# A change to a kernel

A Trainium2 kernel in raw Bass. Each change is traced through the code before it is run; then its result is given, and at the end why.

## The inputs

The reference program's inputs, by name, type and shape:

~~~text
L0_attn_x: float32 [2, 1024, 512]
L0_attn_Wu: float32 [512, 512]
L0_attn_bu: float32 [512]
L0_attn_Wv: float32 [512, 512]
L0_attn_bv: float32 [512]
L0_attn_Wg1: float32 [128, 512]
L0_attn_bg1: float32 [128]
L0_attn_Wg2: float32 [512, 128]
L0_attn_bg2: float32 [512]
L0_attn_conv_w: float32 [512, 1, 3]
L0_attn_conv_b: float32 [512]
L0_ffn_gate_weight: float32 [8, 512]
L0_ffn_wi: float32 [8, 512, 2048]
L0_ffn_wo: float32 [8, 2048, 512]
~~~

## The kernel

This version passes the check below. Parts that the changes do not touch are left out, as marked.

~~~python
from contextlib import ExitStack
import concourse.bass as bass
from concourse import mybir
ALU = mybir.AluOpType
ACT = mybir.ActivationFunctionType
F32 = mybir.dt.float32
F32R = mybir.dt.float32r
BF16 = mybir.dt.bfloat16
I32 = mybir.dt.int32
AX_X = mybir.AxisListType.X
P = 128
BATCH, SEQ, D = 2, 1024, 512
T = BATCH * SEQ
TILES = T // P
DC = D // P
E, INTER = 8, 2048
CAP = 320
SLOTS = E * CAP
PARTS = [(0, 128), (128, 128), (256, 64)]
WIDTHS = range(240, CAP + 1, 16)
GROUP = 4
GROUPS = TILES // GROUP
GT = GROUP * P
UNIT = 512
UNITS = INTER // UNIT
PAIRS = INTER // 512
HALF = 256
STEPS = INTER // HALF
ICS = HALF // P
DH = D // 4
ROW = D + 4
W_COL, STD_COL, MEAN_COL, TOKEN_COL = range(D, ROW)
EPS = 1e-5
KB = 1024
GATE0, BU0, BV0, BG20, CB0, BG10, CW0, SMALL = 0, 32, 36, 40, 44, 48, 49, 64
def build_kernel(nc, x, wuT, wvT, wg1T, wg2T, small_in, wi, wo, out):
    x_tiles = x.rearrange("b (n p) d -> p (b n) d", p=P)
    out_tiles = out[0:T, :].rearrange("(n p) d -> p n d", p=P)
    disp = nc.dram_tensor("disp", [SLOTS + T, ROW], F32, kind="Internal").ap()
    x1 = nc.dram_tensor("x1", [T + SLOTS, D], F32, kind="Internal").ap()
    with ExitStack() as ctx:
        base = (nc.sbuf_base + 31) // 32 * 32
        top = [base]
        def at(name, shape, dt, offset):
            return nc.alloc_sbuf_tensor_at(name, shape, dt, offset=offset)
        def size(shape, dt):
            n = 2 if dt is BF16 else 4
            for s in shape[1:]:
                n *= s
            return (n + 31) // 32 * 32
        def put(name, shape, dt):
            t = at(name, shape, dt, top[0])
            top[0] += size(shape, dt)
            return t
# ... lines 55 to 75 left out
        to_row = put("to_row", [P, TILES], I32)
        taken = put("taken", [P, E + 1], I32)
        slot_rows = put("slot_rows", [P, SLOTS // P], F32)
        res_row = put("res_row", [P, len(PARTS)], I32)
# ... lines 80 to 130 left out
        before = put("before", [P, GROUPS + 1, E], BF16)
        so_far = put("so_far", [P, E], F32)
        assert max(top[0], ffn_top) <= nc.sbuf_usable_end, (top[0], ffn_top, nc.sbuf_usable_end)
        acc = [ctx.enter_context(nc.psum_tensor(f"acc{k}", [P, 512], F32)) for k in range(4)]
        psH = [ctx.enter_context(nc.psum_tensor(f"psH{k}", [P, 512], F32)) for k in range(2)]
        psT = [ctx.enter_context(nc.psum_tensor(f"psT{k}", [P, 512], F32)) for k in range(2)]
# ... lines 137 to 139 left out
        def sem(name):
            return ctx.enter_context(nc.semaphore(name))
        class Layer:
            def __init__(self, n):
# ... lines 144 to 166 left out
                self.wi_hi = sem(f"wi_hi{n}")
                self.wi_lo = sem(f"wi_lo{n}")
                self.wo_hi = sem(f"wo_hi{n}")
                self.wo_lo = sem(f"wo_lo{n}")
# ... lines 171 to 175 left out
                self.acc_done = sem(f"acc_done{n}")
                self.eoT_done = sem(f"eoT_done{n}")
                self.dtok_in = sem(f"dtok_in{n}")
                self.tokT_done = sem(f"tokT_done{n}")
                self.dt_hi = sem(f"dt_hi{n}")
                self.dt_lo = sem(f"dt_lo{n}")
                self.outT_done = sem(f"outT_done{n}")
                self.rows_set = sem(f"rows_set{n}")
                self.meta = sem(f"meta{n}")
                self.may_send = sem(f"may_send{n}")
                self.xr_done = sem(f"xr_done{n}")
                self.out_dve = sem(f"out_dve{n}")
                self.kept = sem(f"kept{n}")
                self.res_out = sem(f"res_out{n}")
# ... lines 190 to 198 left out
        g_lo = sem("g_lo")
        pool_const = sem("pool_const")
        dve_const = sem("dve_const")
        zero_out = sem("zero_out")
        dve_seq = sem("dve_seq")
        pad_set = sem("pad_set")
        x1_tile = [sem(f"x1_tile{j}") for j in range(GROUP)]
        x1_in = [sem(f"x1_in{g}") for g in range(1, GROUPS)]
# ... lines 207 to 233 left out
        TURNED = (acc[0], acc[1], psH[1], psH[0])
        HELD = [(2, psH[1]), (0, psT[0]), (1, psT[1])]
        RING = 1 + 3 * DC
        def i_gate(g, c):
            return 1 + RING * g + 3 * c
        def i_u(g, c):
            return i_gate(g, c) + 1
        def i_v(g, c):
            return i_gate(g, c) + (3 if c == DC - 1 and g < GROUPS - 1 else 2)
        def i_h(g):
            return i_u(g - 1, DC - 1) + 1 if g else 0
        def convT(g, c):
            return xn[:, GROUP * g + c, 0:D]
        @block.sync
        def _(sp):
# ... lines 249 to 259 left out
            def load_wi(s, e, u, k):
                sp.dma_start(raw_wi[k][:, :, :],
                             wi[bass.ds(e, 1), :, u * UNIT:(u + 1) * UNIT]
                             .rearrange("a (c p) i -> p (a c) i", p=P)).then_inc(s.wi_in[k], 16)
            def load_wo(s, e, u, k):
                sp.dma_start(raw_wo[k][:, :, :],
                             wo[bass.ds(e, 1), u * UNIT:(u + 1) * UNIT, :]
                             .rearrange("a (c p) d -> p (a c) d", p=P)).then_inc(s.wo_in[k], 16)
            def load_tokens(s, e):
                sp.dma_start(dtok[:, 0:2, :], disp[bass.ds(e * CAP, 256), :]
                             .rearrange("(c p) d -> p c d", p=P)).then_inc(s.dtok_in, 16)
                sp.dma_start(dtok[0:64, 2, :], disp[bass.ds(e * CAP + 256, 64), :]).then_inc(s.dtok_in, 16)
            for n, s in enumerate(layers):
                if n == 1:
# ... lines 274 to 285 left out
                if n == 1:
                    q = slice((GROUPS - 1) * GROUP, TILES)
                    sp.dma_start(out_tiles[:, q, :], xt[:, q, :]).then_inc(s.kept, 16)
                def next_tokens(e, following, s=s):
                    sp.wait_ge(s.tokT_done, DC * e + DC)
                    sp.wait_ge(s.xr_done, 3 * e + 3)
                    sp.wait_ge(s.meta, 4 * e + 4)
                    load_tokens(s, following)
                def ahead(e, k, s=s):
                    if k == 2:
                        next_tokens(e, e + 1)
                    done = e * STEPS + 2 * (k + 1)
                    sp.wait_ge(s.wi_lo, done)
                    load_wi(s, e + (k + 2) // UNITS, (k + 2) % UNITS, k % 2)
                    sp.wait_ge(s.wo_lo, done)
                    load_wo(s, e + (k + 2) // UNITS, (k + 2) % UNITS, k % 2)
                for k in range(UNITS):
                    ahead(0, k)
                    if n == 0:
                        q = slice(k * T // UNITS, (k + 1) * T // UNITS)
                        sp.dma_start(x1[q, :], x.rearrange("b l d -> (b l) d")[q, :]).then_inc(s.kept, 16)
                if n == 0:
                    sp.wait_ge(s.xn_done, GROUPS)
                    sp.wait_ge(s.xn_done0, 1)
                    sp.dma_start(raw_u[0][:, :, :], wuT.rearrange("(c p) r -> p c r", p=P)).then_inc(w_raw_in, 16)
                    sp.dma_start(raw_u[1][:, :, :], wvT.rearrange("(c p) r -> p c r", p=P)).then_inc(w_raw_in, 16)
                    sp.dma_start(raw_g1[:, :, :], wg1T.rearrange("(c p) r -> p c r", p=P)).then_inc(w_raw_in, 16)
                    sp.dma_start(raw_g2[:, :], wg2T).then_inc(w_raw_in, 16)
                with sp.Fori(1, E - 1) as e:
                    for k in range(UNITS):
                        ahead(e, k)
                for k in range(UNITS - 2):
                    ahead(E - 1, k)
                next_tokens(E - 1, 0)
                if n == 0:
                    sp.wait_ge(uv_lo, 2 * DC)
                    sp.wait_ge(g_lo, 2)
                    sp.wait_ge(s.res_out, 48 * E)
                    x1_tiles = x1[0:T, :].rearrange("(n p) d -> p n d", p=P)
                    for j in range(GROUP):
                        sp.dma_start(xt[:, j, :], x1_tiles[:, j, :]).then_inc(x1_tile[j], 16)
                    for g in range(1, GROUPS):
                        q = slice(g * GROUP, (g + 1) * GROUP)
                        sp.dma_start(xt[:, q, :], x1_tiles[:, q, :]).then_inc(x1_in[g - 1], 16)
            sp.wait_ge(layers[1].res_out, 48 * E)
        @block.gpsimd
        def _(pool):
            pool.memset(ident[:, :], 0.0).then_inc(pool_const, 1)
            pool.memset(tri[:, :], 1.0).then_inc(pool_const, 1)
            pool.memset(ones[:, :], 1.0).then_inc(pool_const, 1)
            pool.memset(expo[:, :], -0.5).then_inc(pool_const, 1)
            pool.wait_ge(pool_const, 4)
            pool.affine_select(out=ident[:, :], in_=ident[:, :], compare_op=ALU.not_equal, fill=1.0,
                               base=0, pattern=[[-1, P]], channel_multiplier=1).then_inc(pool_const, 1)
            pool.affine_select(out=tri[:, :], in_=tri[:, :], compare_op=ALU.is_ge, fill=0.0,
                               base=0, pattern=[[1, P]], channel_multiplier=-1).then_inc(pool_const, 1)
            pool.iota(desc[:, :, :], [[-1, E], [0, GROUP]], base=E, channel_multiplier=0,
                      allow_small_or_imprecise_dtypes=True).then_inc(pool_const, 1)
            pool.iota(slot0[:, :, :], [[CAP, E], [0, GROUP]], base=-1, channel_multiplier=0,
                      allow_small_or_imprecise_dtypes=True).then_inc(pool_const, 1)
            pool.iota(spare[:, :], [[P, TILES]], base=SLOTS, channel_multiplier=1,
                      allow_small_or_imprecise_dtypes=True).then_inc(pool_const, 1)
            pool.iota(slot_rows[:, :], [[1, SLOTS // P]], base=T, channel_multiplier=SLOTS // P,
                      allow_small_or_imprecise_dtypes=True).then_inc(pool_const, 1)
            def power(g, var_sem, rstd_sem):
                pool.wait_ge(var_sem, g + 1)
                q = slice(g * GROUP, (g + 1) * GROUP)
                pool.tensor_tensor(rstd[:, q], var[:, q], expo[:, q], ALU.pow).then_inc(rstd_sem, 1)
                pool.wait_ge(rstd_sem, 2 * g + 1)
                pool.tensor_tensor(shift[:, q], neg_mean[:, q], rstd[:, q], ALU.mult).then_inc(rstd_sem, 1)
            def columns(g, s):
                pool.wait_ge(s.rstd_done, 2 * g + 2)
                q = slice(g * GROUP, (g + 1) * GROUP)
                pool.tensor_tensor(xn[:, q, STD_COL], var[:, q], rstd[:, q], ALU.mult).then_inc(s.cols_done, 1)
                pool.tensor_copy(xn[:, q, MEAN_COL], mv[:, q, 0]).then_inc(s.cols_done, 1)
            def scatter(g, s):
                pool.wait_ge(s.rows_done, g + 1)
                pool.wait_ge(s.xn_done, g + 1)
                if g == 0 and n == 0:
                    pool.wait_ge(s.xn_done0, 1)
                pool.wait_ge(s.slots_set, 1)
                pool.wait_ge(s.rows_set, 16)
                pool.wait_ge(s.cols_done, 2 * g + 2)
                if s is layers[0] and g == 0:
                    pool.wait_ge(zero_out, 64)
                for t in range(g * GROUP, (g + 1) * GROUP):
                    pool.indirect_dma_start(disp[:, :], bass.IndirectOffsetOnAxis(ap=to_row[:, t:t + 1], axis=0),
                                            xn[:, t, :], None).then_inc(s.scattered, 16)
            def set_rows(s):
                pool.dma_start(disp[0:SLOTS, TOKEN_COL].rearrange("(p r) -> p r", p=P),
                               slot_rows[:, :], allow_slow_non_contiguous=True).then_inc(s.rows_set, 16)
            s0 = layers[0]
            for n, s in enumerate(layers):
                pool.sem_inc(s.eotok_free, 1)
                pool.iota(xn[:, :, TOKEN_COL], [[P, TILES]], base=0, channel_multiplier=1,
                          allow_small_or_imprecise_dtypes=True).then_inc(s.slots_set, 1)
                if n == 0:
                    pool.wait_ge(pool_const, 10)
                else:
                    pool.wait_ge(s0.dtok_in, 32 * (E + 1))
                set_rows(s)
                if n == 0:
                    for g in range(GROUPS):
                        power(g, s.var_done, s.rstd_done)
                        columns(g, s)
                    for g in range(GROUPS):
                        scatter(g, s)
                else:
                    pool.wait_ge(n_var, 1)
                    for c in (0, SEQ + 1):
                        pool.memset(xT[:, :, c:c + 1], 0.0).then_inc(n_pad, 1)
                    power(0, n_var, n_rstd)
                    for g in range(GROUPS + 2):
                        if g + 1 < GROUPS:
                            power(g + 1, n_var, n_rstd)
                        if g >= 2:
                            power(g - 2, s.var_done, s.rstd_done)
                            columns(g - 2, s)
                    for g in range(GROUPS):
                        scatter(g, s)
                target = (x1, out)[n]
                def expert(e, s=s, target=target):
                    pool.wait_ge(s.meta, 4 * e + 4)
                    pool.wait_ge(s.kept, 16 * (UNITS if s is s0 else GROUPS))
                    for i, (k, _) in enumerate(HELD):
                        m = PARTS[k][1]
                        pool.wait_ge(s.out_dve, 3 + 3 * e + i + 1)
                        pool.sem_inc(s.may_send, 1)
                        pool.indirect_dma_start(target[:, :],
                                                bass.IndirectOffsetOnAxis(ap=res_row[0:m, k:k + 1], axis=0),
                                                eotok[0:m, k, :], None).then_inc(s.res_out, 16)
                    pool.wait_ge(s.res_out, 48 * e + 48)
                    pool.sem_inc(s.eotok_free, 1)
                with pool.Fori(0, E) as e:
                    expert(e)
        @block.scalar
        def _(act):
            copy = ACT.Copy
            for n, s in enumerate(layers):
                act.sem_inc(s.gelu_done, ICS)
                act.sem_inc(s.eoT_done, 1)
                def norm(g, rstd_sem, xn_sem, tiles=GROUP):
                    act.wait_ge(rstd_sem, 2 * (g + 1))
                    for t in range(g * GROUP, g * GROUP + tiles):
                        ins = act.activation(xn[:, t, 0:D], xt[:, t, :], ACT.Identity,
                                             bias=shift[:, t:t + 1], scale=rstd[:, t:t + 1])
                    ins.then_inc(xn_sem, 1)
                def copy_tokens(g, s=s):
                    for c in range(DC):
                        act.wait_ge(s.xT_done, DC * g + c + 1)
                        if c == 0 and g >= 2:
                            act.wait_ge(s.logits_done, g - 1)
                        act.activation(xTt[:, g % 2, c, :], psT[c % 2][:, :], copy).then_inc(s.xT_copied, 1)
                def exps(g, s=s):
                    act.wait_ge(s.diff_done, g + 1)
                    act.activation(sel[:, g % 2], sel[:, g % 2], ACT.Exp).then_inc(s.exp_done, 1)
                if n == 0:
                    norm(0, s.rstd_done, s.xn_done, GROUP // 2)
                for g in range(GROUPS):
                    if n == 1 and g >= 2:
                        norm(g, s.rstd_done, s.xn_done)
                    if n == 0 or g >= 2:
                        copy_tokens(g)
                    if n == 0 and g + 1 < GROUPS:
# ... lines 450 to 455 left out
                def wi_split(e, step, s=s):
                    k = (step // 2) % 2
                    if step % 2 == 0:
                        act.wait_ge(s.wi_in[k], 32 * e + 16 * (step // 4 + 1))
                    act.wait_ge(s.h_ready, ICS * STEPS * e + ICS * (step + 1))
                    act.activation(wih[:, step % 2, :, :],
                                   raw_wi[k][:, :, (step % 2) * HALF:(step % 2 + 1) * HALF],
                                   copy).then_inc(s.wi_hi, 1)
                def wo_split(e, step, s=s):
                    k = (step // 2) % 2
                    if step % 2 == 0:
                        act.wait_ge(s.wo_in[k], 32 * e + 16 * (step // 4 + 1))
                        act.wait_ge(s.mm2a_done, PAIRS * e + step // 2 + 1)
                    else:
                        act.wait_ge(s.acc_done, DC * (PAIRS * e + step // 2 + 1))
                    act.activation(woh[:, step % 2, :, :],
                                   raw_wo[k][:, (step % 2) * ICS:(step % 2 + 1) * ICS, :],
                                   copy).then_inc(s.wo_hi, 1)
                def tokens(e, c, s=s):
                    act.wait_ge(s.tokT_done, DC * e + c + 1)
                    act.activation(dth[:, c, :], TURNED[c][:, 0:CAP], copy).then_inc(s.dt_hi, 1)
                wi_split(0, 0)
                wi_split(0, 1)
                for c in range(DC):
                    tokens(0, c)
                wo_split(0, 0)
                def gelus(e, step, s=s):
                    act.wait_ge(s.ht_lo, STEPS * e + step + 1)
                    for j in range(ICS):
                        ic = ICS * step + j
                        act.wait_ge(s.h_ready, 2 * ICS + ICS * STEPS * e + ic + 1)
                        act.activation(gel[:, step % 2, j, :], psH[j][:, 0:CAP],
                                       ACT.Gelu).then_inc(s.gelu_done, 1)
                def mixer_weights(i):
                    if i == 0:
                        act.wait_ge(w_raw_in, 64)
                        act.activation(wg1[0][:, :, :], raw_g1[:, :, :], copy).then_inc(g_hi, 1)
                        act.activation(wg2[0][:, :], raw_g2[:, :], copy).then_inc(g_hi, 1)
                    for step in (2 * i, 2 * i + 1):
                        k, c = divmod(step, DC)
                        act.activation((wu, wv)[k][0][:, c, :], raw_u[k][:, c, :], copy).then_inc(uv_hi, 1)
                def expert(e, last, s=s):
                    for i in range(PAIRS):
                        a, b = 2 * i, 2 * i + 1
                        wo_split(e, b)
                        gelus(e, a)
                        if not last or a + 2 < STEPS:
                            wi_split(e, a + 2)
                        gelus(e, b)
                        if not last or b + 2 < STEPS:
                            wi_split(e, b + 2)
                        if i < len(PARTS):
                            m = PARTS[i][1]
                            act.wait_ge(s.out_dve, 3 + 3 * e)
                            act.wait_ge(s.dtok_in, 32 * e + 32)
                            act.activation(xr[0:m, i, :], dtok[0:m, i, 0:D], ACT.Identity,
                                           bias=dtok[0:m, i, MEAN_COL:MEAN_COL + 1],
                                           scale=dtok[0:m, i, STD_COL:STD_COL + 1]).then_inc(s.xr_done, 1)
                        if last and s is layers[0]:
                            mixer_weights(i)
                        if not last or a + 2 < STEPS:
                            wo_split(e, a + 2)
                    for c in range(DC):
                        act.wait_ge(s.acc_done, DC * (PAIRS * e + PAIRS) + c + 1)
                        act.activation(eoT[:, c, :], acc[c][:, 0:CAP], copy).then_inc(s.eoT_done, 1)
                    for c in range(DC):
                        tokens(e + 1, c)
                with act.Fori(0, E - 1) as e:
                    expert(e, False)
                expert(E - 1, True)
                if n == 1:
                    break
                nxt = layers[1]
                def place(g):
                    return 1 + (g % 2) * GT
                def take_xT(g):
                    if g == 2:
                        act.wait_ge(d_tap, 2 * DC)
                    if g == 3:
                        act.wait_ge(d_conv, 2 * DC)
                    if g >= 2:
                        act.wait_ge(p_ring, i_v(g - 2, DC - 1) + 1)
                    for c in range(DC):
                        act.wait_ge(n_T, DC * g + c + 1)
                        act.activation(xT[:, c, place(g):place(g) + GT], psT[c % 2][:, :], copy).then_inc(n_xT, 1)
                        act.wait_ge(n_xT, DC * g + c + 1)
                        act.activation(xTh[g % 2][:, c, :], xT[:, c, place(g):place(g) + GT],
                                       copy).then_inc(n_xTh, 1)
                def conv_mid(g):
                    for c in range(DC):
                        act.activation(convT(g, c), xT[:, c, place(g):place(g) + GT], ACT.Identity,
                                       bias=small[:, CB0 + c:CB0 + c + 1],
                                       scale=small[:, CW0 + 3 * c + 1:CW0 + 3 * c + 2]).then_inc(a_conv, 1)
                def relu(g):
                    act.wait_ge(p_ring, i_h(g) + 1)
                    if g >= 1:
                        act.wait_ge(d_hl, g)
                    act.activation(hid[:, :], acc[i_h(g) % 4][:, :], ACT.Relu,
                                   bias=small[:, BG10:BG10 + 1]).then_inc(a_h, 1)
                def glob_hi(i):
                    g, c = divmod(i, DC)
                    act.wait_ge(d_glob, i + 1)
                    if g >= 2:
                        act.wait_ge(p_uv, GROUP * (g - 1))
                    act.activation(glh[:, g % 2, c, :], vg[c % 2][:, :], copy).then_inc(a_glh, 1)
# ... lines 561 to 563 left out
                for g in range(GROUPS):
                    more = g + 1 < GROUPS
                    for c in range(DC):
                        i = DC * g + c
# ... lines 568 to 576 left out
                        if c == 1:
                            if more:
                                norm(g + 1, n_rstd, n_xn)
                        if c == 2:
                            if more:
                                take_xT(g + 1)
                            else:
                                copy_tokens(0, nxt)
                        if c == 3:
                            if more:
                                relu(g + 1)
                            if g >= 2:
# ... lines 589 to 593 left out
        def _(dve):
            seq = [0]
            def then(ins):
                ins.then_inc(dve_seq, 1)
                seq[0] += 1
            def settle():
                dve.wait_ge(dve_seq, seq[0])
            def lo(out, full, hi):
                return dve.tensor_tensor(out, full, hi.bitcast(F32), ALU.subtract)
            def moments(g, var_sem, loaded):
                q = slice(g * GROUP, (g + 1) * GROUP)
                for j in range(GROUP):
                    if loaded and (j == 0 or loaded[j] is not loaded[j - 1]):
                        dve.wait_ge(loaded[j], 16)
                    then(dve.bn_stats(stats[:, j, :], xt[:, g * GROUP + j, :]))
# ... lines 609 to 615 left out
            def norm_half(rstd_sem, xn0_sem):
                dve.wait_ge(rstd_sem, 1)
                for t in range(GROUP // 2, GROUP):
                    ins = dve.tensor_scalar(xn[:, t, 0:D], xt[:, t, :], mv[:, t, 0:1], rstd[:, t:t + 1],
                                            ALU.subtract, ALU.mult)
                ins.then_inc(xn0_sem, 1)
            by_t = "p e t -> p t e"
            def over(a, k):
                return t4[:, a, k:k + 1, :].to_broadcast(each)
# ... lines 625 to 680 left out
            def all_taken(s):
                dve.wait_ge(s.rank_done, GROUPS + 1)
                dve.tensor_copy(taken[:, 0:E], ps_logit[0][:, 0:E]).then_inc(s.taken_done, 1)
            def start_count(s):
                then(dve.memset(so_far[:, :], 0.0))
                dve.memset(before[:, 0, :], 0.0).then_inc(s.before_done, 1)
            dve.memset(zeros[:, :], 0.0).then_inc(dve_const, 1)
            then(dve.memset(taken[:, E:E + 1], 0))
            then(dve.memset(one_col[:, :], 1.0))
            for n, s in enumerate(layers):
                dve.sem_inc(s.ht_lo, 2)
                dve.sem_inc(s.out_dve, 3)
                if n == 0:
                    start_count(s)
                    moments(0, s.var_done, x_tile)
                    norm_half(s.rstd_done, s.xn_done0)
                    for g in range(1, GROUPS):
                        moments(g, s.var_done, [x_in[g - 1]] * GROUP)
                    dve.wait_ge(pool_const, 10)
                for g in range(n, GROUPS + 1):
                    route(g, s)
                dve.memset(dtok[64:P, 2, 0:D], 0.0).then_inc(pad_set, 1)
                all_taken(s)
                if n == 0:
# ... lines 705 to 707 left out
                def wi_split(e, step, s=s):
                    k = (step // 2) % 2
                    dve.wait_ge(s.wi_hi, STEPS * e + step + 1)
                    lo(wil[:, step % 2, :, :], raw_wi[k][:, :, (step % 2) * HALF:(step % 2 + 1) * HALF],
                       wih[:, step % 2, :, :]).then_inc(s.wi_lo, 1)
                def wo_split(e, step, s=s):
                    k = (step // 2) % 2
                    dve.wait_ge(s.wo_hi, STEPS * e + step + 1)
                    lo(wol[:, step % 2, :, :], raw_wo[k][:, (step % 2) * ICS:(step % 2 + 1) * ICS, :],
                       woh[:, step % 2, :, :]).then_inc(s.wo_lo, 1)
                def tokens(e, c, s=s):
                    dve.wait_ge(s.dt_hi, DC * e + c + 1)
                    lo(dtl[:, c, :], TURNED[c][:, 0:CAP], dth[:, c, :]).then_inc(s.dt_lo, 1)
                wi_split(0, 0)
                wi_split(0, 1)
                for c in range(DC):
                    tokens(0, c)
                wo_split(0, 0)
                def hidden_split(e, step, s=s):
                    k = step % 2
                    dve.wait_ge(s.gelu_done, ICS + ICS * (STEPS * e + step + 1))
                    if k == 0:
                        dve.wait_ge(s.mm2a_done, PAIRS * e + step // 2 + 1)
                    else:
                        dve.wait_ge(s.acc_done, DC * (PAIRS * e + step // 2 + 1))
                    dve.tensor_copy(hth[:, k, :, :], gel[:, k, :, :]).then_inc(s.ht_hi, 1)
                    dve.wait_ge(s.ht_hi, STEPS * e + step + 1)
                    lo(htl[:, k, :, :], gel[:, k, :, :], hth[:, k, :, :]).then_inc(s.ht_lo, 1)
                def mixer_weights(i):
                    if i == 0:
                        dve.wait_ge(g_hi, 2)
                        lo(wg1[1][:, :, :], raw_g1[:, :, :], wg1[0][:, :, :]).then_inc(g_lo, 1)
                        lo(wg2[1][:, :], raw_g2[:, :], wg2[0][:, :]).then_inc(g_lo, 1)
                    for step in (2 * i, 2 * i + 1):
                        k, c = divmod(step, DC)
                        dve.wait_ge(uv_hi, step + 1)
                        w = (wu, wv)[k]
                        lo(w[1][:, c, :], raw_u[k][:, c, :], w[0][:, c, :]).then_inc(uv_lo, 1)
                def expert(e, last, s=s):
                    for i in range(PAIRS):
                        a, b = 2 * i, 2 * i + 1
                        wo_split(e, b)
                        hidden_split(e, a)
                        if not last or a + 2 < STEPS:
                            wi_split(e, a + 2)
                        hidden_split(e, b)
                        if not last or b + 2 < STEPS:
                            wi_split(e, b + 2)
                        if i == 1:
                            dve.wait_ge(s.dtok_in, 32 * e + 32)
                            dve.wait_ge(s.eotok_free, e + 1)
                            for m, parts in ((P, slice(0, 2)), (PARTS[2][1], slice(2, 3))):
                                dve.tensor_copy(slot_w[0:m, parts], dtok[0:m, parts, W_COL]).then_inc(s.meta, 1)
                                dve.tensor_copy(res_row[0:m, parts], dtok[0:m, parts, TOKEN_COL]
                                                ).then_inc(s.meta, 1)
                        if last and s is layers[0]:
                            mixer_weights(i)
                        if not last or a + 2 < STEPS:
                            wo_split(e, a + 2)
                    for c in range(DC):
                        tokens(e + 1, c)
                    dve.wait_ge(s.eotok_free, e + 1)
                    dve.wait_ge(s.meta, 4 * e + 4)
                    dve.wait_ge(s.xr_done, 3 * e + 3)
                    for i, (k, bank) in enumerate(HELD):
                        m = PARTS[k][1]
                        dve.wait_ge(s.outT_done, e + 1)
                        dve.scalar_tensor_tensor(eotok[0:m, k, :], bank[0:m, :], slot_w[0:m, k:k + 1],
                                                 xr[0:m, k, :], ALU.mult, ALU.add).then_inc(s.out_dve, 1)
                with dve.Fori(0, E - 1) as e:
                    expert(e, False)
                expert(E - 1, True)
                if n == 1:
                    break
                nxt = layers[1]
                def place(g):
                    return 1 + (g % 2) * GT
                def xT_lo(g):
                    for c in range(DC):
                        dve.wait_ge(n_xTh, DC * g + c + 1)
                        if c == 0 and g >= 2:
                            dve.wait_ge(p_ring, i_v(g - 2, DC - 1) + 1)
                        lo(xTl[g % 2][:, c, :], xT[:, c, place(g):place(g) + GT],
                           xTh[g % 2][:, c, :]).then_inc(n_xTl, 1)
                def split_h(g):
                    dve.wait_ge(a_h, g + 1)
                    dve.tensor_copy(hh[:, :], hid[:, :]).then_inc(d_hh, 1)
                    dve.wait_ge(d_hh, g + 1)
                    lo(hl[:, :], hid[:, :], hh[:, :]).then_inc(d_hl, 1)
                def glob_lo(i):
                    g, c = divmod(i, DC)
                    dve.wait_ge(a_glh, i + 1)
                    lo(gll[:, g % 2, c, :], vg[c % 2][:, :], glh[:, g % 2, c, :]).then_inc(d_gll, 1)
                def adds(w):
                    dve.wait_ge(p_conv, w + 1)
                    dve.tensor_tensor(xt[:, w, :], psT[w % 2][:, :], xt[:, w, :], ALU.add).then_inc(d_addc, 1)
                    dve.wait_ge(p_uv, w + 1)
                    dve.wait_ge(d_addc, w + 1)
                    dve.tensor_tensor(xt[:, w, :], psH[w % 2][:, :], xt[:, w, :], ALU.add).then_inc(d_addu, 1)
# ... lines 807 to 833 left out
                def tap(g, k):
                    q = place(g) + k - 1
                    if k == 0:
                        dve.wait_ge(n_pad, 2)
                    else:
                        dve.wait_ge(n_xT, DC * (g + 2 - g % 2))
                    for c in range(DC):
                        dve.wait_ge(d_tap if k else a_conv, DC * g + c + 1)
                        dve.scalar_tensor_tensor(
                            convT(g, c), xT[:, c, q:q + GT],
                            small[:, CW0 + 3 * c + k:CW0 + 3 * c + k + 1], convT(g, c),
                            ALU.mult, ALU.add).then_inc(d_conv if k else d_tap, 1)
                def next_moments(g):
                    dve.wait_ge(d_addu, GROUP * (g + 1))
                    moments(g, nxt.var_done, None)
# ... lines 849 to 852 left out
                for g in range(GROUPS):
                    more = g + 1 < GROUPS
                    for c in range(DC):
                        chain(g, c)
                        if c == 0 and more:
                            moments(g + 1, n_var, [x1_in[g]] * GROUP)
                        if c == 1:
                            tap(g, 0)
                        if c == 2:
                            if more:
                                xT_lo(g + 1)
                            if g >= 2:
# ... lines 865 to 872 left out
                    adds(GROUP * (GROUPS - 1) + j)
                next_moments(GROUPS - 1)
                route(0, nxt)
        @block.tensor
        def _(pe):
            def product(out, lhs, rhs, first, last):
                (lh, ll), (rh, rl) = lhs, rhs
                pe.matmul(out, lh, rh, start=first, stop=False)
                pe.matmul(out, lh, rl, start=False, stop=False)
                return pe.matmul(out, ll, rh, start=False, stop=last)
            def onto(out, lhs, rhs):
                (lh, ll), (rh, rl) = lhs, rhs
                pe.matmul(out, lh, rh, start=False, stop=False, skip_group_check=True)
                pe.matmul(out, lh, rl, start=False, stop=False, skip_group_check=True)
                return pe.matmul(out, ll, rh, start=False, stop=False, skip_group_check=True)
            turned = []
            def turn_bank(freed_by, value):
                k = len(turned)
                if k >= 2:
                    pe.wait_ge(*turned[k - 2])
                turned.append((freed_by, value))
                return psT[k % 2]
            tokens = pe.alloc_register("tokens")
            pe.wait_ge(pool_const, 10)
            for n, s in enumerate(layers):
                pe.sem_inc(s.h_ready, 2 * ICS)
                pe.sem_inc(s.mm2a_done, 1)
                pe.sem_inc(s.acc_done, DC)
                def turn(g, s=s):
                    pe.wait_ge(s.xn_done, g + 1)
                    if g == 0 and s is layers[0]:
                        pe.wait_ge(s.xn_done0, 1)
                    for c in range(DC):
                        to = turn_bank(s.xT_copied, DC * g + c + 1)
                        for j in range(GROUP):
                            ins = pe.transpose(to[:, j * P:(j + 1) * P],
                                               xn[:, GROUP * g + j, c * P:(c + 1) * P], ident[:, :])
                        ins.then_inc(s.xT_done, 1)
                def logits(g, s=s):
                    pe.wait_ge(s.xT_copied, DC * g + DC)
                    if g == 0:
                        if s is layers[0]:
                            pe.wait_ge(small_loaded, 16)
                        else:
                            pe.wait_ge(d_vg, DC * GROUPS)
                    if g >= 2:
                        pe.wait_ge(s.lg_copied, g - 1)
# ... lines 920 to 923 left out
                def logits_by_tokens(g, s=s):
                    pe.wait_ge(s.lgT_copied, g + 1)
                    for j in range(GROUP):
                        ins = pe.transpose(ps_logit[g % 2][:, j * E:(j + 1) * E], lgT[:, j * P:(j + 1) * P],
                                           ident[0:E, 0:E])
                    ins.then_inc(s.lg_turned, 1)
                def ranks(g, s=s):
                    a = g % 2
                    out = ps_rank[a].rearrange("p (e t) -> p e t", e=E)
                    pe.wait_ge(s.oh_done, g + 1)
                    pe.wait_ge(s.before_done, g + 1)
                    if g >= 2:
                        pe.wait_ge(s.rank_used, g - 1)
                    pe.matmul(out, tri[:, :], ohb[:, a], start=True, stop=False)
                    for k in range(1, GROUP):
                        pe.matmul(out[:, :, k:], ones[:, :], ohb[:, a, :, 0:GROUP - k], start=False, stop=False)
                    pe.matmul(out, ones[:, :], before[:, g, :].unsqueeze(2).to_broadcast(each),
                              start=False, stop=True).then_inc(s.rank_done, 1)
                if n == 0:
                    turn(0)
# ... lines 944 to 954 left out
                pe.matmul(ps_logit[0][:, 0:E], ones[:, :], before[:, GROUPS, :],
                          start=True, stop=True).then_inc(s.rank_done, 1)
                def turn_tokens(e, c, s=s):
                    for k, (q, _) in enumerate(PARTS):
                        ins = pe.transpose(TURNED[c][:, q:q + P], dtok[:, k, c * P:(c + 1) * P], ident[:, :])
                    ins.then_inc(s.tokT_done, 1)
                def clear_acc():
                    for c in range(DC):
                        pe.matmul(acc[c][:, 510:512], ones[:, :], ones[:, 0:2], start=True, stop=True)
                def mm1(e, step, k, w, s=s):
                    pe.wait_ge(s.wi_lo, STEPS * e + step + 1)
                    for j in range(ICS):
                        pe.wait_ge(s.gelu_done, ICS * (STEPS * e + step) + j + 1)
                        if k == 0 and j == 0:
                            pe.wait_ge(s.dt_lo, DC * e + DC)
                        if k == 0 and j == 1:
                            pe.wait_ge(s.out_dve, 3 * e + 1)
                        for c in range(DC):
                            i = slice(j * P, (j + 1) * P)
                            ins = product(psH[j][:, 0:w], (wih[:, k, c, i], wil[:, k, c, i]),
                                          (dth[:, c, 0:w], dtl[:, c, 0:w]), c == 0, c == DC - 1)
                        ins.then_inc(s.h_ready, 1)
                def mm2(e, step, k, w, s=s):
                    pe.wait_ge(s.wo_lo, STEPS * e + step + 1)
                    pe.wait_ge(s.ht_lo, 2 + STEPS * e + step + 1)
                    for c in range(DC):
                        for j in range(ICS):
                            d = slice(c * P, (c + 1) * P)
                            ins = onto(acc[c][:, 0:w], (woh[:, k, j, d], wol[:, k, j, d]),
                                       (hth[:, k, j, 0:w], htl[:, k, j, 0:w]))
                        if k == 1:
                            ins.then_inc(s.acc_done, 1)
                    if k == 0:
                        ins.then_inc(s.mm2a_done, 1)
                def turn_out(e, s=s):
                    pe.wait_ge(s.out_dve, 3 * e + 3)
                    for c in range(DC):
                        pe.wait_ge(s.eoT_done, 1 + DC * e + c + 1)
                        for k, bank in HELD[1:]:
                            q, m = PARTS[k]
                            pe.transpose(bank[0:m, c * P:(c + 1) * P], eoT[:, c, q:q + m], ident[:, :])
                    pe.wait_ge(s.dt_lo, DC * e + DC + 3)
                    clear_acc()
                    k, bank = HELD[0]
                    q, m = PARTS[k]
                    for c in range(DC):
                        ins = pe.transpose(bank[0:m, c * P:(c + 1) * P], eoT[:, c, q:q + m], ident[:, :])
                    ins.then_inc(s.outT_done, 1)
                pe.wait_ge(s.wi_lo, 1)
                pe.wait_ge(s.dtok_in, 32)
                pe.wait_ge(pad_set, n + 1)
                for c in range(DC):
                    turn_tokens(0, c)
                pe.wait_ge(s.dt_lo, 2)
                clear_acc()
                def expert(e, w):
                    with pe.Fori(0, PAIRS) as i:
                        mm1(e, 2 * i, 0, w)
                        mm1(e, 2 * i + 1, 1, w)
                        mm2(e, 2 * i, 0, w)
                        mm2(e, 2 * i + 1, 1, w)
                def dispatch(what, n=n):
                    last = len(WIDTHS) - 1
                    pe.br(f"{what}_test_0_{n}")
                    for k, w in enumerate(WIDTHS):
                        with nc.body(f"{what}_test_{k}_{n}", valid_engines=[pe.engine]):
                            if k < last:
                                pe.br_lt(tokens, w + 1, on_true=f"{what}_{w}_{n}", on_false=f"{what}_test_{k + 1}_{n}")
                            else:
                                pe.br(f"{what}_{w}_{n}")
                pe.wait_ge(s.taken_done, 1)
                pe.reg_load(tokens, taken[0:1, 0:1])
                with pe.Fori(0, E) as e:
                    head = nc.cur_bb
                    dispatch("run")
                    for w in WIDTHS:
                        with nc.body(f"visit_{w}_{n}", valid_engines=[pe.engine]):
                            pe.wait_ge(pool_const, 10)
                            pe.br(f"visit_end_{w}_{n}")
                        with nc.body(f"run_{w}_{n}", valid_engines=[pe.engine]):
                            expert(e, w)
                            pe.br(f"join_{n}")
                        with nc.body(f"visit_end_{w}_{n}", valid_engines=[pe.engine]):
                            pe.wait_ge(pool_const, 10)
                            pe.br(f"visited_{n}")
                    nc.switch_bb(f"join_{n}", parent=head)
                    pe.reg_load(tokens, taken[0:1, bass.ds(e + 1, 1)])
                    dispatch("visit")
                    nc.switch_bb(f"visited_{n}", parent=head)
                    pe.wait_ge(s.dtok_in, 32 * e + 64)
                    for c in range(DC):
                        if c < 2:
                            pe.wait_ge(s.eoT_done, 1 + DC * e + c + 1)
                        turn_tokens(e + 1, c)
                    turn_out(e)
                if n == 1:
                    break
                used = []
                def bank(freed_by, value):
                    u = len(used)
                    if u >= 4:
                        pe.wait_ge(*used[u - 4])
                    used.append((freed_by, value))
                    return acc[u % 4][:, :]
                turned.clear()
                def turn_group(g):
                    pe.wait_ge(n_xn, g + 1)
                    if g == 0:
                        pe.wait_ge(n_xn0, 1)
                    for c in range(DC):
                        to = turn_bank(n_xT, DC * g + c + 1)
                        for j in range(GROUP):
                            ins = pe.transpose(to[:, j * P:(j + 1) * P],
                                               xn[:, GROUP * g + j, c * P:(c + 1) * P], ident[:, :])
                        ins.then_inc(n_T, 1)
                def turn_conv(g, j):
                    if j == 0:
                        pe.wait_ge(d_conv, DC * (g + 1))
                    to = turn_bank(d_addc, GROUP * g + j + 1)
                    for c in range(DC):
                        ins = pe.transpose(to[:, c * P:(c + 1) * P], convT(g, c)[:, j * P:(j + 1) * P],
                                           ident[:, :])
                    ins.then_inc(p_conv, 1)
                def times_wu(g, j):
                    w = GROUP * g + j
                    a = g % 2
                    if j == 0:
                        pe.wait_ge(d_gll, DC * (g + 1))
                    if w >= 2:
                        pe.wait_ge(d_addu, w - 1)
                    q = slice(j * P, (j + 1) * P)
                    for c in range(DC):
                        ins = product(psH[j % 2][:, :], (glh[:, a, c, q], gll[:, a, c, q]),
                                      (wu[0][:, c, :], wu[1][:, c, :]), c == 0, c == DC - 1)
                    ins.then_inc(p_uv, 1)
                def hidden(g):
                    a = g % 2
                    to = bank(a_h, g + 1)
                    for c in range(DC):
                        pe.wait_ge(n_xTl, DC * g + c + 1)
                        ins = product(to, (wg1[0][:, c, :], wg1[1][:, c, :]), (xTh[a][:, c, :], xTl[a][:, c, :]),
                                      c == 0, c == DC - 1)
                    ins.then_inc(p_ring, 1)
                def projection(g, w, c, freed_by):
                    a = g % 2
                    to = bank(freed_by, DC * g + c + 1)
                    r = slice(c * P, (c + 1) * P)
                    for k in range(DC):
                        ins = product(to, (w[0][:, k, r], w[1][:, k, r]), (xTh[a][:, k, :], xTl[a][:, k, :]),
                                      k == 0, k == DC - 1)
                    ins.then_inc(p_ring, 1)
# ... lines 1106 to 1110 left out
                for g in range(GROUPS):
                    more = g + 1 < GROUPS
                    for c in range(DC):
                        if c == 0:
                            pe.wait_ge(d_hl, g + 1)
                        to = bank(a_gate, DC * g + c + 1)
                        r = slice(c * P, (c + 1) * P)
                        product(to, (wg2[0][:, r], wg2[1][:, r]), (hh[:, :], hl[:, :]), True, True).then_inc(p_ring, 1)
                        projection(g, wu, c, d_ug)
                        if c == DC - 1 and more:
                            hidden(g + 1)
                        projection(g, wv, c, d_vg)
                        if c == 2:
                            if more:
                                turn_group(g + 1)
                            else:
# ... lines 1127 to 1137 left out
def kernel(L0_attn_x, L0_attn_Wu, L0_attn_bu, L0_attn_Wv, L0_attn_bv, L0_attn_Wg1, L0_attn_bg1, L0_attn_Wg2,
# ... lines 1139 to 1142 left out
    def cols(v):
        v = np.asarray(v).reshape(np.shape(v)[0] // P, P, -1)
        return v.transpose(1, 0, 2).reshape(P, -1)
# ... lines 1146 to 1162 left out
    }
    nc = bacc.Bacc("TRN2", target_bir_lowering=False, num_devices=1)
    sent, args = {}, []
    for name, a in arrays.items():
        a = np.ascontiguousarray(a)
        sent[f"in_{name}"] = a
        args.append(nc.dram_tensor(f"in_{name}", a.shape, mybir.dt.from_np(a.dtype), kind="ExternalInput").ap())
    out = nc.dram_tensor("out_x", (T + SLOTS, D), F32, kind="ExternalOutput").ap()
# ... lines 1171 to 1173 left out
~~~

## The check

Each version is built for the chip and then run in the instruction-level simulator with its race detector on. The run must end, and the outputs must be finite and agree with the reference within bounds. A version can fail by a data race, a semaphore race, a deadlock, NaN or inf, wrong values, a read of memory that it has not written, or a refusal by the build. The simulator fills memory that was never written with NaN and refuses most reads of bytes that still belong to an earlier tile.

## Change 1, to the kernel above

~~~diff
--- before.py
+++ after.py
@@ -26,6 +26,7 @@
 PAIRS = INTER // 512
 HALF = 256
 STEPS = INTER // HALF
+BLOCK = 256
 ICS = HALF // P
 DH = D // 4
 ROW = D + 4
@@ -316,7 +317,6 @@
                         ahead(e, k)
                 for k in range(UNITS - 2):
                     ahead(E - 1, k)
-                next_tokens(E - 1, 0)
                 if n == 0:
                     sp.wait_ge(uv_lo, 2 * DC)
                     sp.wait_ge(g_lo, 2)
@@ -382,7 +382,7 @@
                 if n == 0:
                     pool.wait_ge(pool_const, 10)
                 else:
-                    pool.wait_ge(s0.dtok_in, 32 * (E + 1))
+                    pool.wait_ge(s0.dtok_in, 32 * E)
                 set_rows(s)
                 if n == 0:
                     for g in range(GROUPS):
@@ -423,7 +423,7 @@
             copy = ACT.Copy
             for n, s in enumerate(layers):
                 act.sem_inc(s.gelu_done, ICS)
-                act.sem_inc(s.eoT_done, 1)
+                act.sem_inc(s.eoT_done, DC)
                 def norm(g, rstd_sem, xn_sem, tiles=GROUP):
                     act.wait_ge(rstd_sem, 2 * (g + 1))
                     for t in range(g * GROUP, g * GROUP + tiles):
@@ -518,8 +518,9 @@
                     for c in range(DC):
                         act.wait_ge(s.acc_done, DC * (PAIRS * e + PAIRS) + c + 1)
                         act.activation(eoT[:, c, :], acc[c][:, 0:CAP], copy).then_inc(s.eoT_done, 1)
-                    for c in range(DC):
-                        tokens(e + 1, c)
+                    if not last:
+                        for c in range(DC):
+                            tokens(e + 1, c)
                 with act.Fori(0, E - 1) as e:
                     expert(e, False)
                 expert(E - 1, True)
@@ -764,8 +765,9 @@
                             mixer_weights(i)
                         if not last or a + 2 < STEPS:
                             wo_split(e, a + 2)
-                    for c in range(DC):
-                        tokens(e + 1, c)
+                    if not last:
+                        for c in range(DC):
+                            tokens(e + 1, c)
                     dve.wait_ge(s.eotok_free, e + 1)
                     dve.wait_ge(s.meta, 4 * e + 4)
                     dve.wait_ge(s.xr_done, 3 * e + 3)
@@ -893,6 +895,7 @@
                 turned.append((freed_by, value))
                 return psT[k % 2]
             tokens = pe.alloc_register("tokens")
+            later = pe.alloc_register("later")
             pe.wait_ge(pool_const, 10)
             for n, s in enumerate(layers):
                 pe.sem_inc(s.h_ready, 2 * ICS)
@@ -986,27 +989,21 @@
                             ins.then_inc(s.acc_done, 1)
                     if k == 0:
                         ins.then_inc(s.mm2a_done, 1)
-                def turn_out(e, s=s):
-                    pe.wait_ge(s.out_dve, 3 * e + 3)
-                    for c in range(DC):
-                        pe.wait_ge(s.eoT_done, 1 + DC * e + c + 1)
+                def turn_out(e, more=True, s=s):
+                    pe.wait_ge(s.out_dve, 3 * e)
+                    for c in range(DC):
+                        pe.wait_ge(s.eoT_done, DC * e + c + 1)
                         for k, bank in HELD[1:]:
                             q, m = PARTS[k]
                             pe.transpose(bank[0:m, c * P:(c + 1) * P], eoT[:, c, q:q + m], ident[:, :])
-                    pe.wait_ge(s.dt_lo, DC * e + DC + 3)
-                    clear_acc()
+                    if more:
+                        pe.wait_ge(s.dt_lo, DC * e + 3)
+                        clear_acc()
                     k, bank = HELD[0]
                     q, m = PARTS[k]
                     for c in range(DC):
                         ins = pe.transpose(bank[0:m, c * P:(c + 1) * P], eoT[:, c, q:q + m], ident[:, :])
                     ins.then_inc(s.outT_done, 1)
-                pe.wait_ge(s.wi_lo, 1)
-                pe.wait_ge(s.dtok_in, 32)
-                pe.wait_ge(pad_set, n + 1)
-                for c in range(DC):
-                    turn_tokens(0, c)
-                pe.wait_ge(s.dt_lo, 2)
-                clear_acc()
                 def expert(e, w):
                     with pe.Fori(0, PAIRS) as i:
                         mm1(e, 2 * i, 0, w)
@@ -1021,32 +1018,40 @@
                             if k < last:
                                 pe.br_lt(tokens, w + 1, on_true=f"{what}_{w}_{n}", on_false=f"{what}_test_{k + 1}_{n}")
                             else:
+                                if what == "run":
+                                    pe.addr_align(BLOCK, offset=BLOCK - 1, max_nops=0)
                                 pe.br(f"{what}_{w}_{n}")
                 pe.wait_ge(s.taken_done, 1)
-                pe.reg_load(tokens, taken[0:1, 0:1])
+                pe.wait_ge(pad_set, n + 1)
+                pe.wait_ge(s.wi_lo, 1)
+                pe.reg_mov(later, 0)
                 with pe.Fori(0, E) as e:
+                    pe.reg_load(tokens, taken[0:1, bass.ds(e, 1)])
+                    top_bb = nc.cur_bb
+                    dispatch("visit")
+                    nc.switch_bb(f"visited_{n}", parent=top_bb)
+                    pe.wait_ge(s.dtok_in, 32 * e + 32)
+                    for c in range(DC):
+                        if c < 2:
+                            pe.wait_ge(s.eoT_done, DC * e + c + 1)
+                        turn_tokens(e, c)
+                    with pe.If_lt(later, 1):
+                        pe.wait_ge(s.dt_lo, 3)
+                        clear_acc()
+                    with pe.Else():
+                        turn_out(e)
+                    pe.reg_mov(later, 1)
                     head = nc.cur_bb
                     dispatch("run")
                     for w in WIDTHS:
-                        with nc.body(f"visit_{w}_{n}", valid_engines=[pe.engine]):
-                            pe.wait_ge(pool_const, 10)
-                            pe.br(f"visit_end_{w}_{n}")
                         with nc.body(f"run_{w}_{n}", valid_engines=[pe.engine]):
                             expert(e, w)
                             pe.br(f"join_{n}")
-                        with nc.body(f"visit_end_{w}_{n}", valid_engines=[pe.engine]):
-                            pe.wait_ge(pool_const, 10)
+                        with nc.body(f"visit_{w}_{n}", parent=top_bb, valid_engines=[pe.engine]):
+                            pe.addr_align(BLOCK, offset=BLOCK - 1, max_nops=0)
                             pe.br(f"visited_{n}")
                     nc.switch_bb(f"join_{n}", parent=head)
-                    pe.reg_load(tokens, taken[0:1, bass.ds(e + 1, 1)])
-                    dispatch("visit")
-                    nc.switch_bb(f"visited_{n}", parent=head)
-                    pe.wait_ge(s.dtok_in, 32 * e + 64)
-                    for c in range(DC):
-                        if c < 2:
-                            pe.wait_ge(s.eoT_done, 1 + DC * e + c + 1)
-                        turn_tokens(e + 1, c)
-                    turn_out(e)
+                turn_out(E, False)
                 if n == 1:
                     break
                 used = []
~~~

### Trace

1. The diff, hunk by hunk.
 - `BLOCK = 256` is a new constant.
 - sync: the last `next_tokens(E - 1, 0)` goes (`dtok`, `s.dtok_in`).
 - gpsimd: the layer-1 wait on `s0.dtok_in` becomes `32 * E`.
 - scalar: the seed of `s.eoT_done` goes from 1 to `DC` = 4.
 - scalar and vector: `tokens(e + 1, c)` is skipped for the last expert (`dth`, `dtl`, `dt_hi`, `dt_lo`).
 - tensor: new register `later`. `turn_out` now serves expert e-1 and clears `acc` only if `more`. The preamble's token turn and `clear_acc` move into the loop.
 - tensor loop: one `reg_load` per trip, the visit dispatch first, an `If_lt`/`Else`, then the run dispatch. `visit_end` bodies go, `addr_align` appears, and `turn_out(E, False)` follows the loop.

2. `dtok_in` totals. The first load gives 32. `ahead(e, 2)` runs for e = 0, then 1..E-2, then E-1 only for k = 0, 1. That makes seven `next_tokens`, with `following` = 1..7, so the total is 32 + 224 = 256 = `32 * E`. The tensor waits `32 * e + 32` need 32 at e=0, 160 at e=4 and 256 at e=7. All are reachable, each a full count for every load issued by then. The pool's 256 means every layer-0 read of `disp` has landed before `set_rows` rewrites it. A value such as 64 cannot be filled by a later pair, because `next_tokens(1, 2)` waits for `tokT_done` 8, which follows the tensor wait for 64.

3. Did the removed load carry waits that protected `dtok` for layer 1? It held `tokT_done` 32, `xr_done` 24 and `meta` 32. The sync queue still holds `sp.wait_ge(s.res_out, 48 * E)` in layer 0. That value needs the last sends, hence `out_dve` 3+24, which vector writes after waiting `meta` 32, `xr_done` 24 and `outT_done` 8. The last `outT_done` comes from tensor after all token turns. Every reader of `dtok` is therefore finished through that chain.

4. `tokT_done` and `dt_lo`. Tensor turns experts 0..7, giving `tokT_done` 32. Scalar handles `tokens(0, c)` plus `e + 1` for e = 0..6, also eight sets, and vector the same: `dt_lo` 32. `mm1` at e=7 waits `DC * 7 + 4` = 32. Both sides drop the ninth set together, so nobody waits for 36.

5. `eoT_done`. With seed 4, expert e's chunk c raises it to 4 + 4e + c + 1. Trip e=0 waits 1 and 2, met by the seed. Trip e=1 waits 5 and 6, which are expert 0's chunks 0 and 1. `turn_out(1)` waits 5..8 and `turn_out(8, False)` waits 33..36, with 36 the final count. The only incrementer is scalar in its own order, so the seed cannot be confused with a copy: no tested threshold up to 4 is meant to denote a copy.

6. `out_dve`. Seed 3, three per expert. `turn_out(e)` waits 3e: 3 at e=1 (nothing output yet, `psT` free), 12 at e=4 (experts 0..2), 24 at e=8 (experts 0..6). That is exactly the old `3 * e' + 3` with e' = e-1. `mm1` at k=0, j=1 waits 3e+1, the first output of expert e-1, which reads `psH[1]`. At e=7 that is 22 = 3 + 18 + 1. It closes.

7. Does the new order deadlock? At trip e tensor turns tokens e, then waits `dt_lo` 4e+3. Vector reaches `tokens(e, 2)` at the tail of expert e-1, after only `dt_hi` waits. Scalar reaches `tokens` after its four `eoT` copies, which need `acc_done` up to 4 + 16e of that layer, given by `mm2` in the previous trip. Vector then waits `outT_done` e, incremented by `turn_out(e)` in the same tensor trip. For e-1 = 7 vector skips tokens and waits `outT_done` 8, supplied by `turn_out(8, False)` after the loop. The cycle is open.

8. Banks at e=0. `turn_tokens` writes `acc[0]`, `acc[1]`, `psH[1]`, `psH[0]`. Before it stand `taken_done`, `pad_set` n+1 and `wi_lo` 1, as well as `dtok_in` 32; the old preamble had the last three. `wi_lo` comes from vector after `all_taken`, so putting `taken_done` ahead creates no cycle: it needs `rank_done`, already issued by tensor. `clear_acc` then waits `dt_lo` 3, past the reads of `acc[0]` and `acc[1]`, while the remaining set is in `psH[0]`.

9. Banks at e≥1. `clear_acc` follows `eoT_done` 4e+4, so all four `acc` banks are copied out, and `dt_lo` 4e+3, so the turned tokens of `acc[0]`, `acc[1]` and `psH[1]` have been read. The `start=True` matmul clears the whole bank's written bits, as the Trainium skill's PSUM page says, so the `onto` chain overwrites first. Columns 510:512 lie outside 0:320.

10. The tail skips `clear_acc`. Does anything accumulate on stale bits afterwards? The visible mixer products start with `first=True`, and layer 1 clears `acc` again in trip 0. The last `psH[1]` transpose needs its gelu reader finished. Scalar does gelus before the `eoT` copies, and tensor waits for `eoT_done` 36. No token set sits in `psH[1]` then.

11. Mixer reuse of `psT` and `acc` without first waits: `turn_group(0)` waits `n_xn`, which depends on `x1_tile` loads issued after `res_out` 384, past the last reads of `psT` by vector. Lines 1106 to 1110 are left out, but the dropped ninth token set only removed users of these banks.

12. Control flow and counts. `reg_load` takes `taken[e]` for e = 0..7, columns that `all_taken` writes. Both dispatches use that value, the expert's own count, equal to the old choice. Layer 1's rewrite of `taken` waits for that layer's `rank_done`, after tensor's layer-0 loads. `later` is 0 at e=0 and 1 afterwards, and is reset per layer, so `turn_out(0)` never runs. Labels carry `n` and `w`, each defined once; `visit_w` jumps to `visited_n`, `run_w` to `join_n`.

13. `addr_align(BLOCK, offset=BLOCK - 1, max_nops=0)` places a branch at the end of a 256-instruction block, the fetch block size the Trainium skill's advanced-details page gives. Its handling of `max_nops=0` is not shown. It carries no operand or semaphore, and padding before an unconditional branch would be harmless.

14. Weighing. The riskiest new access is the `psH[1]` transpose in `turn_out`, now issued in the next trip and, at the tail, without a `dt_lo` wait. It closes on `pe.wait_ge(s.dt_lo, DC * e + 3)` in the loop and on `eoT_done` 36 at the tail. All shifted counts balance. What remains is builder behaviour around the alignment call and the branch blocks; the forecast is a pass.

Verdict before the run: it passes the check (chance of passing: 82 in 100).

### Result

The version passed the check. It also gave the right result on a Trainium2 chip.

## Why change 1 passed

A near version failed with a data race:

~~~text
PsumBankConflict: PSUM bank conflict (core 0): PE WRITE(acc0) and the earlier DVE WRITE(acc0) both use PSUM bank 0, partitions 0-31, and nothing orders them: the earlier instruction is DVE instruction #142 and engine PE is only synchronized with DVE instructions through #141.
Prior Instruction I-1952 : DVE Memset wait:S[taken_done0]>=1 out=[dt.float32@acc0_set:[[512, 128], [1, 512]]] mode=Const constant=0  update:S[dve_seq]++1
[cut]
~~~

From that version to this one:

~~~diff
--- before.py
+++ after.py
@@ -1024,4 +1024,5 @@
                 pe.wait_ge(s.taken_done, 1)
                 pe.wait_ge(pad_set, n + 1)
+                pe.wait_ge(s.wi_lo, 1)
                 pe.reg_mov(later, 0)
                 with pe.Fori(0, E) as e:
~~~

The easiest place to break is the first write into `acc[0]`. The change deletes the preamble that held `pe.wait_ge(s.wi_lo, 1)` and moves `turn_tokens(e, c)` into the loop, whose first trip transposes into `TURNED[0]`, that is `acc[0]`.

The near version's message shows a vector Memset of `acc0_set`, waiting for `taken_done0` ≥ 1 and incrementing only `dve_seq`. Its source line is not printed; it likely stands in the part left out after `all_taken(s)`. `pe.wait_ge(s.taken_done, 1)` orders tensor only through vector instruction #141; the Memset is #142. The PE write is likely the first transpose in `turn_tokens`, since the message names the bank but not that instruction.

The passing version keeps `pe.wait_ge(s.wi_lo, 1)` before the loop. Vector raises `wi_lo` in `wi_split(0, 0)`, later on its own queue, which the Trainium skill's TensorE page calls strict FIFO. The same wait protected this bank in the old preamble.

The deciding rule comes from the message and from the skill's PSUM page: two engines on one bank and quadrant must be ordered, whatever bytes they touch. Elsewhere the shifted counts balance: `dtok_in` ends at 256, `dt_lo` at 32, `eoT_done` at 36, and `turn_out(E, False)` supplies `outT_done` 8.

The trace in hindsight. The forecast was right. Step 8 decided it by listing `wi_lo` 1 among the waits before the first turn and noting that it "comes from vector after `all_taken`". It did not say what that wait protects, because the Memset is not printed. Steps 2 to 7 recount correctly, including 256, 32, 36 and 22. Step 11 leaned on left-out lines for the mixer's banks, and step 13 on a guess about `addr_align`. The result settles that the build accepts the alignment call and the branch blocks, and that the run ends with right values in the simulator and on the chip.

To carry over. When a preamble is folded into a loop, list each wait it held and keep it ahead of the access that it protects. A semaphore raised by one vector instruction does not cover the vector instruction after it.
